# A change to a kernel

A Trainium2 kernel in raw Bass. Each change is traced through the code before it is run; then its result is given, and at the end why.

## The inputs

From the reference program:

~~~python
kernel_name = 'mk_gnn_preln_d1_gnn_r64_4a9130'
~~~

The reference program's inputs, by name, type and shape:

~~~text
x: float32 [50000, 256]
src: int32 [12500]
dst: int32 [12500]
edge_type_2: int32 [12500]
edge_weight: float32 [12500]
L0_gnn_W_src: float32 [256, 256]
L0_gnn_W_dst: float32 [256, 256]
L0_gnn_att_src: float32 [2, 8, 32]
L0_gnn_att_dst: float32 [2, 8, 32]
L0_gnn_bias: float32 [256]
L0_gnn_ln1_g: float32 [256]
L0_gnn_ln1_b: float32 [256]
L0_gnn_ln2_g: float32 [256]
L0_gnn_ln2_b: float32 [256]
L0_gnn_ffn_W1: float32 [1024, 256]
L0_gnn_ffn_b1: float32 [1024]
L0_gnn_ffn_W2: float32 [256, 1024]
L0_gnn_ffn_b2: float32 [256]
~~~

## The kernel

This version passes the check below. Parts that the changes do not touch are left out, as marked.

~~~python
from contextlib import ExitStack
import numpy as np
import concourse.bass as bass
from concourse import mybir
F32 = mybir.dt.float32
F32R = mybir.dt.float32r
I32 = mybir.dt.int32
ALU = mybir.AluOpType
ACT = mybir.ActivationFunctionType
AX = mybir.AxisListType.X
P = 128
TG = 4
GR = TG * P
HEADS = 8
# ... lines 15 to 17 left out
NODES = 50000
class Step:
    def __init__(self, k, off, turn=2):
        self.k, self.off, self.turn = k, off, turn
# ... lines 22 to 28 left out
    def before(self, bufs):
        return (self.turn // bufs) * self.k + self.off // bufs
    @property
    def half(self):
        return self.before(2)
    @property
    def par(self):
        return self.off % 2
    def exists(self, count):
        return not isinstance(self.n, int) or 0 <= self.n < count
def chunks(j):
    return [Step(j.k, 2 * j.off + q, 2 * j.turn) for q in range(2)]
def wait_count(eng, sem, count):
    if not (isinstance(count, int) and count <= 0):
        eng.wait_ge(sem, count)
# ... lines 44 to 55 stand in the diff
PLACE_AT = range(4, 49, 3)
RSTD_AT = (len(PLACE_AT) + 8, len(PLACE_AT) + 18, len(PLACE_AT) + 58)
STATS2_AT = 12
RELU2_AT = 26
def steps(eng, body, first, last, lo, hi, turn=2):
    for s in range(first, lo):
        body(Step(0, s, turn))
    if hi > lo:
        with eng.Fori(lo // turn, hi // turn) as k:
            for s in range(turn):
                body(Step(k, s, turn))
    for s in range(max(lo, hi), last):
        body(Step(0, s, turn))
def build(nc, x, ends_cols, next_cols, type_cols, weight_cols, dst_line, w_src_t, w_dst_t,
          att_src, att_dst, bias, g1, b1, g2, b2, g1_cols, b1_cols, w1_t, ffn_b1_cols, w2_t, ffn_b2, out):
    NROWS, D = x.shape
    NT = NODES // P + 1
    NG = (NT + TG - 1) // TG
    NR = NT * P
    NCH = next_cols.shape[1]
    EP = NCH * P
    BW = EP // BLOCKS
    NPAIR = NCH // 2
    C = D // HEADS
    KC = D // P
    F = w1_t.shape[1]
    MF = F // P
    SC = 2 * HEADS
    WV = D + 2 * SC
    EMPTY = EP + NCH
    SQ = 32
    QS = P // SQ
# ... lines 88 to 94 stand in the diff
    s_type = nc.dram_tensor("s_type", (EP, 1), I32, kind="Internal").ap()
    s_weight = nc.dram_tensor("s_weight", (EP, 1), I32, kind="Internal").ap()
    h_rows = [nc.dram_tensor(f"h_rows_{i}", (GR, D), F32, kind="Internal").ap() for i in range(2)]
    z_rows = [nc.dram_tensor(f"z_rows_{i}", (GR, D), F32, kind="Internal").ap() for i in range(2)]
    x_tiles = x[0:NR].rearrange("(p t) d -> p t d", p=P)
    out_tiles = out[0:NR].rearrange("(p t) d -> p t d", p=P)
    line_row = line.rearrange("e o -> o e")
    with ExitStack() as ctx:
        def sb(name, shape, dt=F32):
            return ctx.enter_context(nc.sbuf_tensor(name, shape, dt))
        def sem(name):
            return ctx.enter_context(nc.semaphore(name))
# ... lines 107 to 110 left out
        ident = sb("ident", [P, P])
        ones, eps, unread = (sb(name, [P, 1]) for name in ("ones", "eps", "unread"))
        rows = sb("rows", [P, 6, D])
        hidden_bias = sb("hidden_bias", [P, MF])
        minus_half = sb("minus_half", [P, 2 * TG])
# ... lines 116 to 121 stand in the diff
        h = sb("h", [P, 2, TG, D])
        stat = sb("stat", [P, TG, 6])
# ... lines 124 to 132 left out
        arena = sb("arena", [P, ARENA])
        used = [0]
        def part(dims, dt=None):
            n = int(np.prod(dims))
            a = arena[:, used[0]:used[0] + n]
            used[0] += n
            assert used[0] <= ARENA
            if dt is not None:
                a = a.bitcast(dt)
            if len(dims) == 2:
                a = a.rearrange("p (a b) -> p a b", a=dims[0])
            if len(dims) == 3:
                a = a.rearrange("p (a b c) -> p a b c", a=dims[0], b=dims[1])
            return a
        edge_ends = part([NCH, 2], I32)
        src_i, dst_i = edge_ends[:, :, 0], edge_ends[:, :, 1]
        next_i, type_i = part([NCH], I32), part([NCH], I32)
        ew, type_1, type_0, last = (part([NCH]) for _ in range(4))
        dst_f = part([NCH + 1])
# ... lines 152 to 158 stand in the diff
        line_ch = part([P + 2], I32)
        line_f = part([P + 2])
        bounds = part([3, NCH])
        firsts, lasts, befores = (bounds[:, n, :] for n in range(3))
        up, down = part([NCH]), part([NCH])
        starts_here, whole, fin_keep, gin_keep = (part([NCH]) for _ in range(4))
        fin_new, gin_new, fin, gin = (part([NCH]) for _ in range(4))
        in_first, in_last, not_first, not_last = (part([P]) for _ in range(4))
        reset_f, reset_b, keep_f, keep_b = (part([P]) for _ in range(4))
        edge_max, edge_sum = part([2, HEADS]), part([2, HEADS])
        minus_dst = part([NCH])
        fix_row = part([NCH], I32)
# ... lines 171 to 173 left out
        base = part([4, D])
        msg_late = arena[:, edges_end:edges_end + (SB - SBN) * 2 * D].rearrange("p (a b) -> p a b", b=D)
        assert edges_end + (SB - SBN) * 2 * D <= used[0]
        both = part([2 * NCH, HEADS])
        alpha, own = both[:, 0:NCH, :], both[:, NCH:2 * NCH, :]
        soft = part([NCH, HEADS])
        records_at = used[0]
        cand, scan_a, scan_b = (part([HEADS, P]) for _ in range(3))
        prob = part([2 * HEADS, P])
        rec_out = arena[:, records_at:records_at + 2 * RO * D].rearrange("p (a b) -> p a b", a=2 * RO)
# ... lines 184 to 190 stand in the diff
        used[0] = edges_end
        w_src, w_dst = part([KC, D]), part([KC, D])
# ... lines 193 to 196 left out
        all_dst, all_num = part([EP], I32), part([BW], I32)
# ... lines 198 to 221 left out
        ps_t, ps_x, ps_f, ps_a = pb("ps_t"), pb("ps_x"), pb("ps_f"), pb("ps_a")
        (weights_in, rows_in, cols_in, consts, setup_step, hidden_in, hidden_pe, hidden_made, proj_hi_ready, weights_split, line_in,
         flag_sum, flag_pe, flag_done, all_in, num_ready, rank_step, ranked, moved_copied, sorted_out, sorted_in, in_order,
# ... lines 225 to 231 stand in the diff
         x_res_ready, res_part, res_ready, f_done, act_hi_ready, act_f_ready, act_lo_ready, act_used,
         h_stored, z_stored, h_quarters, z_quarters, h_turned, z_turned,
         u_ready, u_stats, u_prepared, u_scaled, out_step, out_ready) = (sem(n) for n in """
         weights_in rows_in cols_in consts setup_step hidden_in hidden_pe hidden_made proj_hi_ready weights_split line_in
         flag_sum flag_pe flag_done all_in num_ready rank_step ranked moved_copied sorted_out sorted_in in_order
# ... lines 237 to 243 stand in the diff
         x_res_ready res_part res_ready f_done act_hi_ready act_f_ready act_lo_ready act_used
         h_stored z_stored h_quarters z_quarters h_turned z_turned
         u_ready u_stats u_prepared u_scaled out_step out_ready""".split())
        def sem_pair(name):
            return [sem(f"{name}_{i}") for i in range(2)]
        rec_in, stored = (sem_pair(n) for n in ("rec_in", "stored"))
# ... lines 250 to 256 stand in the diff
            return a.to_broadcast(dims)
        def records_stored(eng):
            for i in range(RO):
                eng.wait_ge(agg_stored[i], 16 * ((NPAIR + RO - 1 - i) // RO))
        def loaded(j):
            b = j.off % SB
            return msg_soon[:, 2 * b:2 * b + 2, :] if b < SBN else msg_late[:, 2 * (b - SBN):2 * (b - SBN) + 2, :]
        def load_ends(eng, c):
            to = 2 * (NPAIR - ENDS_KEPT)
            eng.dma_start(fix_ends[c:to:2, :, :], sums[0:EP].rearrange("(j p c) d -> c j p d", p=P, c=2)[c][0:NPAIR - ENDS_KEPT, 0:P:P - 1, :]).then_inc(fix_in, 16)
# ... lines 267 to 276 left out
        def front_stats(eng, f):
            wait_count(eng, x_stats, TG * f.n)
            for t in range(TG):
                eng.bn_stats(stat[:, t, :], xb[:, f.off % XB, t, :]).then_inc(stat_step, 1)
            eng.wait_ge(stat_step, TG * f.n + TG)
            eng.sem_inc(dve_gate, 1)
            for t in range(TG):
                eng.bn_aggr(mv[:, f.off % 4, t, :], stat[:, t, :]).then_inc(x_stats, 1)
# ... lines 285 to 332 left out
        def front_project(eng, f, t, c1):
            if t == 0:
                eng.wait_ge(xt_lo, KC * f.n + KC)
            if t < 2:
                wait_count(eng, xs_out, 2 * (f.n - 1) + 1)
                to = ps_x[:, t, 0:c1]
            else:
                wait_count(eng, msg_made, 2 * (f.n - 2) + t - 1)
                wait_count(eng, xs_out, 2 * (f.n - 1))
                to = (ps_f if f.par == 0 else ps_a)[:, t - 2, 0:c1]
# ... lines 343 to 354 left out
        def _(sp):
            sp.dma_start(edge_ends.rearrange("p c o -> p (c o)"), ends_cols).then_inc(cols_in, 16)
            sp.dma_start(next_i, next_cols).then_inc(cols_in, 16)
# ... lines 358 to 377 left out
            sp.wait_ge(in_order, 1)
            sp.dma_start(line_ch[0:NCH, :], bass.AP(line.tensor, 0, [[P, NCH], [1, P + 2]])).then_inc(line_ch_in, 16)
# ... lines 380 to 387 stand in the diff
                    sp.wait_ge(h_ready, TG * (NPAIR - NB + g.n + 1))
                wait_count(sp, nh_ready, TG * (g.n - NB + 1))
                sp.sem_inc(sp_gate, 1)
                wait_count(sp, x_res_ready, g.n - NB + 1)
                sp.dma_start(xb[:, b, 0:tiles(g), :], x_tiles[:, bass.ds(TG * g.n, tiles(g)), :]).then_inc(x_in[b], 16)
            def pair(j):
# ... lines 394 to 396 left out
                sp.dma_start(msgs.rearrange("(j p c) d -> j p c d", p=P, c=2)[j.n],
                             msg_out[:, j.off % MB, :, :]).then_inc(msg_stored[j.off % MB], 16)
# ... lines 399 to 404 stand in the diff
                    return
                b = j.off % SB
# ... lines 407 to 412 left out
                wait_count(sp, agg_done, j.n + 1 - SB)
                sp.dma_start(loaded(j), msgs.rearrange("(j p c) d -> j p c d", p=P, c=2)[j.n]).then_inc(msg_loaded[b // 2], 16)
            def sum_pair(j):
                load_pair(j + SB - 1)
                if not j.exists(NPAIR):
# ... lines 418 to 429 stand in the diff
                sp.wait_ge(stored_n, 16 * (n + 1))
                wait_count(sp, turned, n)
                for q in range(QS):
                    sp.dma_start(to[SQ * q:SQ * q + SQ, :, :], rows_n[n % 2].rearrange("(j n) (q e) -> q n j e", n=SQ, q=QS)[q]).then_inc(landed, 16)
            def nodes(i):
# ... lines 435 to 443 left out
                if o.exists(NG):
                    sp.wait_ge(out_ready, o.n + 1)
                    sp.dma_start(out_tiles[:, bass.ds(TG * o.n, tiles(o)), :], ob[:, o.par, 0:tiles(o), :]).then_inc(stored[o.par], 16)
# ... lines 447 to 451 left out
        def _(pool):
            pool.memset(ident[:, :], 0.0).then_inc(consts, 1)
            pool.memset(ones[:, :], 1.0).then_inc(consts, 1)
            pool.memset(eps[:, :], EPS).then_inc(consts, 1)
            pool.memset(minus_half[:, :], -0.5).then_inc(consts, 1)
            pool.memset(node_rows[:, :], EMPTY).then_inc(empty_set, 1)
            pool.iota(target_i, pattern=[[P, NCH]], base=0, channel_multiplier=1).then_inc(consts, 1)
# ... lines 459 to 466 stand in the diff
                               pattern=[[1, NCH]], channel_multiplier=-1).then_inc(consts, 1)
            pool.affine_select(out=lower, in_=bounds[:, 1, :], compare_op=ALU.is_gt, fill=0.0, base=0,
                               pattern=[[-1, NCH]], channel_multiplier=1).then_inc(consts, 1)
# ... lines 470 to 472 left out
            disorder = pool.value_load(flag_i[0:1, 0:1], min_val=0, max_val=EP)
            with pool.If(disorder > 0):
                pool.wait_ge(weights_split, 2 * KC)
                pool.dma_start(all_dst, line_row[0:1, 1:EP + 1].to_broadcast([P, EP])).then_inc(all_in, 16)
                pool.iota(all_num, pattern=[[1, BW]], base=0, channel_multiplier=0).then_inc(num_ready, 1)
# ... lines 478 to 480 left out
                with pool.Fori(0, NCH) as c:
                    for n, a in enumerate((rank_i, rank1_i, src_i, dst_i, type_i, ew.bitcast(I32))):
                        pool.tensor_copy(moved[:, n:n + 1], a[:, bass.ds(c, 1)]).then_inc(moved_copied, 1)
# ... lines 484 to 490 left out
                for to, of in ((src_i, s_src), (dst_i, line[1:EP + 1]), (next_i, line[2:EP + 2]), (type_i, s_type),
                               (ew.bitcast(I32), s_weight)):
                    pool.dma_start(to, of.rearrange("(c p) o -> p (c o)", p=P), allow_slow_non_contiguous=True).then_inc(sorted_in, 16)
                pool.wait_ge(sorted_in, 16 * 5)
            pool.memset(flag_f, 0.0).then_inc(in_order, 1)
            def gather(j):
                if not j.exists(NPAIR):
                    return
                b = j.off % XB
                for t in range(TG):
                    wait_count(pool, h_ready, TG * (j.n - XB) + t + 1)
                    at = edge_ends[:, 2 * j.n + t % 2, 1 - t // 2:2 - t // 2]
                    pool.indirect_dma_start(xb[:, b, t, :], None, x,
                                            bass.IndirectOffsetOnAxis(ap=at, axis=0)).then_inc(gathered[b], 16)
# ... lines 505 to 515 stand in the diff
                pool.tensor_tensor(n_rstd[:, g.par, :], n_var[:, g.par, :], minus_half[:, 0:TG], ALU.pow).then_inc(n_pow, 1)
                pool.wait_ge(n_pow, g.n + 1)
                pool.tensor_tensor(n_shift[:, g.par, :], n_mm[:, g.par, :], n_rstd[:, g.par, :], ALU.mult).then_inc(n_scaled, 1)
            def pair(j):
                gather(j)
# ... lines 521 to 532 stand in the diff
                pool.sem_inc(pool_gate, 1)
                for t in range(tiles(g)):
                    at = node_rows[:, TG * g.n + t:TG * g.n + t + 1]
                    pool.indirect_dma_start(rec[:, g.par, t, :], None, sums,
                                            bass.IndirectOffsetOnAxis(ap=at, axis=0)).then_inc(rec_in[g.par], 16)
            def first_rstd(n):
# ... lines 539 to 542 left out
                pool.tensor_tensor(y_shift, y_mm, y_rstd, ALU.mult).then_inc(y_scaled, 1)
# ... lines 544 to 546 left out
            def input_residual(n):
                b = node_buf(n)
                pool.wait_ge(x_in[b], 16 * (n.before(NB) + 1))
                wait_count(pool, out_ready, n.n - NB + 1)
                pool.tensor_tensor(x_res[:, n.off % NB], xb[:, b, :, :], wide(rows[:, 4:5, :], [P, TG, D]), ALU.add).then_inc(x_res_ready, 1)
            def first_residual(n):
                pool.wait_ge(z_ready, n.n + 1)
                wait_count(pool, u_ready, 2 * (n.n - 1))
                if n.n == 0:
                    for t in range(TG):
                        ins = pool.tensor_tensor(by_quarter(res[:, n.par, t, :]), by_half(z[:, t, :]), by_quarter(rows[:, 1, :]), ALU.mult)
                    ins.then_inc(res_part, 1)
                else:
                    pool.tensor_tensor(res[:, n.par], z, wide(rows[:, 1:2, :], [P, TG, D]), ALU.mult).then_inc(res_part, 1)
                pool.wait_ge(res_part, n.n + 1)
                pool.tensor_tensor(res[:, n.par], res[:, n.par], wide(rows[:, 2:3, :], [P, TG, D]), ALU.add).then_inc(res_ready, 1)
            def input_lo(a):
                pool.wait_ge(nt_hi, KC * a.n + KC)
                pool.tensor_tensor(xt[1][:, :, :], h_t, xt[0][:, :, :].bitcast(F32), ALU.subtract).then_inc(nt_lo, KC)
            def z_rest(n):
                pool.wait_ge(zt_hi, KC * n.n + KC)
                pool.tensor_tensor(zt[1][:, n.par, :, :], z_t, zt[0][:, n.par, :, :].bitcast(F32), ALU.subtract).then_inc(zt_lo, KC)
# ... lines 569 to 592 left out
            pool.wait_ge(rec_made, 1)
            input_residual(Step(0, 0, 4))
            pool.wait_ge(eq_ready, NPAIR)
            input_residual(Step(0, 1, 4))
# ... lines 597 to 603 stand in the diff
        @block.scalar
        def _(act):
            act.dma_start(w_src, w_src_t.rearrange("(k p) n -> p k n", p=P)).then_inc(weights_in, 16)
# ... lines 607 to 613 stand in the diff
            for k in range(KC):
                act.wait_ge(setup_step, 8 * k + 8)
# ... lines 616 to 644 left out
            def input_relu(a):
# ... lines 646 to 648 left out
                for t in range(TG):
                    to, of = h[:, a.par, t, :], xb[:, node_buf(a), t, :]
# ... lines 651 to 683 left out
            def first_norm(n):
# ... lines 685 to 688 left out
                for t in range(TG):
                    to, of = z[:, t, :], y[:, t, :]
# ... lines 691 to 693 left out
            def z_hi(n):
# ... lines 695 to 699 left out
                for k in range(KC):
                    act.wait_ge(zt_turned, KC * n.n + k + 1)
                    act.copy(zt[0][:, n.par, k, :], ps_t[:, k, :]).then_inc(zt_hi, 1)
# ... lines 703 to 725 left out
                    input_relu(Step(0, 2, 4))
            act.wait_ge(masks_made, 1)
# ... lines 728 to 739 stand in the diff
        @block.vector
        def _(dve):
            def link(ins, s, n):
# ... lines 743 to 751 stand in the diff
            dve.wait_ge(weights_in, 16 * 6)
            n = 0
            for k in range(KC):
                for v in range(4):
                    w = w_src if v < 2 else w_dst
                    link(dve.tensor_tensor(att_prod, w[:, k, :], att[:, v, :], ALU.mult), setup_step, n + 1)
                    link(dve.tensor_reduce(proj_f[:, k, v * HEADS:(v + 1) * HEADS], att_prod.rearrange("p (h c) -> p h c", h=HEADS),
                                           AX, ALU.add), setup_step, n + 2)
                    n += 2
            for c0, c1, of in ((0, D, w_src), (D, WV, proj_f)):
                for k in range(KC):
                    dve.wait_ge(proj_hi_ready, k + 1 if c0 == 0 else KC + k + 1)
                    dve.tensor_tensor(proj[1][:, k, c0:c1], of[:, k, :], proj[0][:, k, c0:c1].bitcast(F32), ALU.subtract).then_inc(weights_split, 1)
            def ffn_scale():
                dve.wait_ge(rows_in, 16 * (7 + 2 * QS))
                for k in range(KC):
                    dve.tensor_scalar(w1[:, k, :], w1[:, k, :], g1_col[:, k:k + 1], None, ALU.mult).then_inc(setup_step, 1)
                dve.tensor_tensor(rows[:, 2, :], rows[:, 2, :], rows[:, 5, :], ALU.add).then_inc(setup_step, 1)
                for q in range(QS):
                    for k in range(KC):
                        p, c = slice(SQ * q, SQ * q + SQ), SQ * (KC * q + k)
                        dve.tensor_tensor(w_lift[p, k, c:c + SQ], w_lift[p, k, c:c + SQ], ident[p, p], ALU.add).then_inc(setup_step, 1)
            def ffn_lo():
                dve.wait_ge(proj_hi_ready, 4 * KC + 1)
                for k in range(KC):
                    dve.tensor_tensor(lift[1][:, k, :], w_lift[:, k, :], lift[0][:, k, :].bitcast(F32), ALU.subtract).then_inc(weights_split, 1)
# ... lines 778 to 784 stand in the diff
                dve.wait_ge(all_in, 16)
                dve.wait_ge(num_ready, 1)
                with dve.Fori(0, NCH) as c:
                    ops = 3 * BLOCKS + 1
                    mine, num = dst_f[:, bass.ds(c + 1, 1)], number_f[:, bass.ds(c, 1)]
                    for q in range(BLOCKS):
# ... lines 791 to 794 left out
                        dve.tensor_scalar(cmp_b, all_num, float(q * BW), num, ALU.add, ALU.is_lt).then_inc(rank_step, 1)
                        dve.wait_ge(rank_step, ops * c + 3 * q + 3)
                        dve.scalar_tensor_tensor(out=cmp_a, in0=all_dst[:, at], scalar=mine, in1=cmp_b, op0=ALU.is_equal,
                                                 op1=ALU.mult, accum_out=counts[:, 2 * q + 1:2 * q + 2]).then_inc(rank_step, 1)
                    dve.wait_ge(rank_step, ops * c + 3 * BLOCKS + 1)
                    dve.tensor_reduce(rank_f[:, bass.ds(c, 1)], counts, AX, ALU.add).then_inc(rank_step, 1)
# ... lines 801 to 804 left out
            dve.tensor_copy(dst_f[:, 1:NCH + 1], dst_i).then_inc(target_step, 1)
            dve.tensor_copy(type_1, type_i).then_inc(target_step, 1)
            dve.tensor_tensor(last, dst_i, next_i, ALU.not_equal).then_inc(target_step, 1)
# ... lines 808 to 816 stand in the diff
                dve.wait_ge(xs_out, 2 * j.n + 2)
                for q in range(2):
                    dve.scalar_tensor_tensor(out=msg_out[:, j.off % MB, q, :], in0=src[:, q, 0:D], scalar=ew[:, 2 * j.n + q:2 * j.n + q + 1],
                                             in1=base[:, 2 * j.par + q, :], op0=ALU.mult, op1=ALU.subtract).then_inc(msg_made, 1)
            def input_stats(g):
                b = node_buf(g)
                dve.wait_ge(x_in[b], 16 * (g.before(NB) + 1))
# ... lines 824 to 832 left out
                dve.tensor_scalar(n_mm[:, g.par, :], n_mv[:, :, 0], -1.0, None, ALU.mult).then_inc(n_prepared, 1)
            def pair(j):
                if (j + 3).exists(NPAIR):
                    dve.wait_ge(gathered[(j + 3).off % XB], 64 * ((j + 3).before(XB) + 1))
# ... lines 837 to 848 left out
                if j.n == -2:
# ... lines 850 to 853 left out
                    dve.tensor_tensor(hidden_bias[:, :], hidden_bias[:, :], ps_a[:, 1, 0:MF], ALU.add).then_inc(hidden_made, 1)
# ... lines 855 to 874 left out
            C = slice(0, NCH)
# ... lines 876 to 887 left out
            def masks_limits():
                settle()
                step(dve.memset(keep_f[C, 0:1], 0.0))
                step(dve.memset(keep_b[C, P - 1:P], 0.0))
                step(dve.tensor_tensor(up[C], up[C], upper[C], ALU.mult))
                step(dve.tensor_tensor(down[C], down[C], lower[C], ALU.mult))
                step(dve.tensor_scalar(starts_here, starts_here, -BIG, None, ALU.mult))
                step(dve.tensor_scalar(whole, whole, -BIG, None, ALU.mult))
                step(dve.tensor_scalar(not_first[C], in_first[C], BIG, -BIG, ALU.mult, ALU.add))
# ... lines 897 to 902 stand in the diff
                step(dve.tensor_tensor(gin_keep[:, 0:NCH - 1], starts_here[:, 1:NCH], whole[:, 1:NCH], ALU.add))
# ... lines 904 to 909 stand in the diff
                step(dve.tensor_tensor(fin_new, firsts, befores, ALU.is_equal))
                step(dve.tensor_tensor(gin_new, firsts, dst_f[:, 1:NCH + 1], ALU.is_equal))
                step(dve.tensor_tensor(fin, fix_row, place_i, ALU.subtract))
                settle()
                step(dve.tensor_tensor(fin_new, fin_new, gin_new, ALU.mult))
                settle()
                step(dve.tensor_tensor(fin, fin, fin_new, ALU.mult))
                settle()
                dve.tensor_tensor(place_i, fin, place_i, ALU.add).then_inc(place_ready, 1)
            t0, t1 = (wide(a.rearrange("p (c o) -> p c o", o=1), [P, NCH, HEADS]) for a in (type_0, type_1))
# ... lines 920 to 944 left out
            C = slice(0, NCH)
            def scan(to, mask, of, first, op0, op1, turn=1):
                for hd in range(HEADS):
                    dve.tensor_tensor_scan(to[C, hd, ::turn], mask[C, ::turn], of[C, hd, ::turn], first, op0, op1).then_inc(scan_step, 1)
# ... lines 949 to 974 left out
            dve.tensor_tensor(own_p[C], turned(ps_x), scan_b[C], ALU.subtract).then_inc(diff_ready, 1)
# ... lines 976 to 982 left out
            for n, a in enumerate((in_first, in_last)):
                for hd in range(HEADS):
                    dve.scalar_tensor_tensor(out=own_p[C, hd, :], in0=a[C], scalar=edge_sum[C, n, hd:hd + 1], in1=own_p[C, hd, :],
                                             op0=ALU.mult, op1=ALU.add).then_inc(scan_step, 1)
# ... lines 987 to 989 left out
            dve.tensor_tensor(edge_p[C], edge_p[C], scan_a[C], ALU.mult).then_inc(coef_ready, 1)
            for k in range(2):
                dve.wait_ge(coef_turned, k + 1)
                dve.tensor_copy(alpha.rearrange("p c h -> p h c")[:, 4 * k:4 * k + 4, :],
                                ps_t[:, k, :].rearrange("p (h e) -> p h e", h=4)[:, :, 0:NCH]).then_inc(coef_out, 1)
            dve.wait_ge(coef_out, 2)
            def weigh(j):
                b = j.off % SB
                dve.wait_ge(msg_loaded[b // 2], 32 * j.before(SB) + (32 if (j - j.n % 2 + 1).exists(NPAIR) else 16))
                m = loaded(j).rearrange("p c (h d) -> p c h d", h=HEADS)
                dve.tensor_tensor(m, m, alpha[:, 2 * j.n:2 * j.n + 2, :].rearrange("p c (h o) -> p c h o", o=1).to_broadcast([P, 2, HEADS, D // HEADS]),
                                  ALU.mult).then_inc(vals_ready, 1)
            def record(j):
                dve.wait_ge(agg_done, j.n + 1)
                wait_count(dve, agg_stored[j.off % RO], 16 * j.before(RO))
                dve.tensor_tensor(rec_out[:, 2 * (j.off % RO):2 * (j.off % RO) + 2, :], ps_a[:, j.par, :].rearrange("p (c d) -> p c d", c=2),
                                  wide(rows[:, 0:1, :], [P, 2, D]), ALU.add).then_inc(rec_made, 1)
            def sum_pair(j):
# ... lines 1008 to 1010 left out
                    record(j - 1)
                if j.n - 2 in TURN_AT:
# ... lines 1013 to 1018 stand in the diff
                dve.sem_inc(dve_gate, 1)
                for k in range(2):
# ... lines 1021 to 1023 left out
            def first_stats(n):
# ... lines 1025 to 1034 left out
                dve.tensor_scalar(y_mm, y_mv[:, :, 0], -1.0, None, ALU.mult).then_inc(y_prepared, 1)
            def turn(n, landed, of, to, turned):
                dve.wait_ge(landed, 64 * (n + 1))
                dve.transpose(to.rearrange("p k n -> p (k n)"), of.rearrange("p j (k f) -> p k j f", k=KC)).then_inc(turned, 1)
            def turn_input(a):
                wait_count(dve, nt_lo, KC * a.n)
# ... lines 1041 to 1044 left out
            def input_lo(a):
                for k in range(KC):
                    dve.wait_ge(nt_hi, KC * a.n + k + 1)
                    dve.tensor_tensor(xt[1][:, k, :], ps_t[:, k, :], xt[0][:, k, :].bitcast(F32), ALU.subtract).then_inc(nt_lo, 1)
            def z_rest(n):
                for k in range(KC):
                    dve.wait_ge(zt_hi, KC * n.n + k + 1)
                    dve.tensor_tensor(zt[1][:, n.par, k, :], ps_t[:, k, :], zt[0][:, n.par, k, :].bitcast(F32),
                                      ALU.subtract).then_inc(zt_lo, 1)
# ... lines 1054 to 1075 left out
            def finish(o):
# ... lines 1077 to 1080 left out
                for t in range(TG):
                    ins = dve.scalar_tensor_tensor(out=ob[:, o.par, t, :], in0=u[:, t, :], scalar=u_rstd[:, t:t + 1],
# ... lines 1083 to 1090 left out
            def nodes(i):
# ... lines 1092 to 1128 left out
                if on and front:
                    lift_add(a)
# ... lines 1131 to 1148 stand in the diff
                for k in range(KC):
                    ins = pe.matmul(ps_a[:, 1, m:m + 1], w1[:, k, m * P:(m + 1) * P], b1_col[:, k:k + 1],
# ... lines 1151 to 1176 left out
            pe.transpose(ps_f[0:HEADS, 0, P:P + NCH], scan_b[0:NCH, :, P - 1], ident[0:NCH, 0:NCH]).then_inc(ends_turned, 1)
            pe.wait_ge(carry_ready, 2)
            pe.transpose(ps_f[0:NCH, 1, 0:HEADS], fin[0:HEADS, :], ident[0:HEADS, 0:HEADS])
            pe.transpose(ps_f[0:NCH, 1, HEADS:2 * HEADS], gin[0:HEADS, :], ident[0:HEADS, 0:HEADS]).then_inc(carry_turned, 1)
            pe.wait_ge(sums_ready, 1)
            pe.matmul(ps_f[0:NCH, 0, 0:HEADS], up[0:NCH, :], scan_b[0:NCH, :, P - 1], start=True, stop=True, skip_group_check=True)
            pe.matmul(ps_f[0:NCH, 0, HEADS:2 * HEADS], down[0:NCH, :], scan_b[0:NCH, :, 0], start=True, stop=True, skip_group_check=True).then_inc(sums_carried, 1)
# ... lines 1184 to 1222 left out
            def ffn2_piece(i, m):
# ... lines 1224 to 1226 left out
                for t in range(tiles(i)):
# ... lines 1228 to 1230 left out
                    to = acc(i)[:, t // 2, (t % 2) * D:(t % 2 + 1) * D]
# ... lines 1232 to 1242 left out
            def lift_tile(a, t):
                if t >= tiles(a):
                    return
                if t == 0:
                    pe.wait_ge(nt_lo, KC * a.n + KC)
                if t % 2 == 0:
                    wait_count(pe, y_made, 2 * a.n - 1 + t // 2)
                to = ps_x[:, t // 2, (t % 2) * D:(t % 2 + 1) * D]
# ... lines 1251 to 1257 left out
            def turn_z(n, front):
                pe.wait_ge(z_ready, n.n + 1)
                pe.wait_ge(nt_lo, KC * (n + front).n + KC)
# ... lines 1261 to 1264 left out
            def nodes(i):
                o, n, a = i - 1, i + 1, i + 2
                back, on, norm, front = o.exists(NG), i.exists(NG), n.exists(NG), a.exists(NG)
                for m in range(MF):
# ... lines 1269 to 1279 left out
                    if m in (5, 6) and front and on:
                        lift_tile(a, 2 * m - 10)
# ... lines 1282 to 1290 stand in the diff
           L0_gnn_ffn_W2, L0_gnn_ffn_b2):
    import concourse.bacc as bacc
# ... lines 1293 to 1336 left out
~~~

## The check

Each version is built for the chip and then run in the instruction-level simulator with its race detector on. The run must end, and the outputs must be finite and agree with the reference within bounds. A version can fail by a data race, a semaphore race, a deadlock, NaN or inf, wrong values, a read of memory that it has not written, or a refusal by the build. The simulator fills memory that was never written with NaN and refuses most reads of bytes that still belong to an earlier tile.

## Change 1, to the kernel above

~~~diff
--- before.py
+++ after.py
@@ -44,12 +44,12 @@
 AB = 4
 LAG = 2
 XB = 4
-RB = 4
 MB = 4
 SB = 20
 SBN = 6
 RO = 4
 ENDS_KEPT = 4
+ENDS_PE = 2
 SPLITS = 9
 NB = 4
 TURN_AT = (1, 8)
@@ -88,7 +88,7 @@
     NQ = GR // SQ
     assert D == KC * P and NODES < NR <= NROWS and NCH % 2 == 0 and NCH < P and EP % BLOCKS == 0 and NPAIR > max(RELU2_AT, PLACE_AT[-1]) and NCH > RSTD_AT[2] and D == 2 * P and QS * KC * SQ == D
     sums = nc.dram_tensor("sums", (EP + NCH + P, D), F32, kind="Internal").ap()
-    row_of = [nc.dram_tensor(f"row_of_{i}", (NROWS + P, 1), I32, kind="Internal").ap() for i in range(RB)]
+    row_of = nc.dram_tensor("row_of", (NROWS + EP, 1), I32, kind="Internal").ap()
     msgs = nc.dram_tensor("msgs", (EP, D), F32, kind="Internal").ap()
     line = nc.dram_tensor("line", (EP + 2, 1), I32, kind="Internal").ap()
     s_src = nc.dram_tensor("s_src", (EP, 1), I32, kind="Internal").ap()
@@ -116,6 +116,8 @@
         node_rows = sb("node_rows", [P, NT], I32)
         xt = [sb(f"xt_{n}", [P, KC, GR], F32R) for n in ("hi", "lo")]
         zt = [sb(f"zt_{n}", [P, 2, KC, GR], F32R) for n in ("hi", "lo")]
+        with nc.sbuf_tensor("ends_at", [P, 2 * ENDS_PE, NCH], F32) as ends_at:
+            pass
         act_hi = sb("act_hi", [P, AB, GR], F32R)
         act_lo = sb("act_lo", [P, AB, GR], F32R)
         xb = sb("xb", [P, XB, TG, D])
@@ -152,7 +154,7 @@
         target_f = part([NCH])
         records = part([NCH, 2], I32)
         target_i, place_i = records[:, :, 0], records[:, :, 1]
-        trash, flag_f = part([1]), part([1])
+        flag_f = part([1])
         flag_i = part([1], I32)
         g1_col, b1_col = part([KC]), part([KC])
         upper, lower = part([NCH]), part([NCH])
@@ -184,7 +186,6 @@
         assert 2 * RO * D <= 2 * HEADS * P
         fix_ends = prob[:, 0:4, :].rearrange("p (a h) e -> p a (h e)", a=2)
         fix_rec = prob[:, 4:6, :].rearrange("p h e -> p (h e)")
-        other_rows = prob[:, 6:2 * HEADS, :].rearrange("p h e -> p (h e)")[:, 0:(RB - 1) * NT].bitcast(I32).rearrange("p (b t) -> p b t", b=RB - 1)
         edge_p, own_p = prob[:, 0:HEADS, :], prob[:, HEADS:2 * HEADS, :]
         distance, eq = part([4, P]), part([4, P])
         msg_soon = part([2 * SBN, D])
@@ -225,7 +226,7 @@
          cols_ready, rows_cleared, empty_set, empty_stored, stat_step, x_stats, x_root, x_pow, x_rstd, x_scaled,
          h_ready, xt_turned, xt_hi, xt_lo, xs_done, xs_out, msg_made, alpha_ready, alpha_turned, alpha_copied, line_ch_in, bounds_step, bounds_turned, mask_step, masks_made,
          scan_step, ends_ready, ends_turned, carry_ready, carry_turned, diff_ready, exp_ready, sums_ready, sums_carried, coef_ready, coef_turned, coef_out,
-         vals_ready, line_turned, distance_made, eq_ready, agg_done, rec_made, fix_in, fix_step, fix_pe, fix_made, fix_stored, target_ready, place_ready, target_step, node_rows_set,
+         vals_ready, line_turned, distance_made, eq_ready, agg_done, rec_made, ends_cleared, ends_made, fix_in, fix_step, fix_pe, fix_made, fix_stored, target_ready, place_ready, target_step, node_rows_set,
          sp_gate, pool_gate, dve_gate, node_rows_in,
          n_stats, n_prepared, n_pow, n_scaled, nh_ready, nt_turned, nt_hi, nt_lo, lifted,
          y_made, y_stats, y_prepared, y_pow, y_scaled, z_ready, zt_turned, zt_hi, zt_lo,
@@ -237,7 +238,7 @@
          cols_ready rows_cleared empty_set empty_stored stat_step x_stats x_root x_pow x_rstd x_scaled
          h_ready xt_turned xt_hi xt_lo xs_done xs_out msg_made alpha_ready alpha_turned alpha_copied line_ch_in bounds_step bounds_turned mask_step masks_made
          scan_step ends_ready ends_turned carry_ready carry_turned diff_ready exp_ready sums_ready sums_carried coef_ready coef_turned coef_out
-         vals_ready line_turned distance_made eq_ready agg_done rec_made fix_in fix_step fix_pe fix_made fix_stored target_ready place_ready target_step node_rows_set
+         vals_ready line_turned distance_made eq_ready agg_done rec_made ends_cleared ends_made fix_in fix_step fix_pe fix_made fix_stored target_ready place_ready target_step node_rows_set
          sp_gate pool_gate dve_gate node_rows_in
          n_stats n_prepared n_pow n_scaled nh_ready nt_turned nt_hi nt_lo lifted
          y_made y_stats y_prepared y_pow y_scaled z_ready zt_turned zt_hi zt_lo
@@ -250,7 +251,7 @@
         msg_stored = [sem(f"msg_stored_{i}") for i in range(MB)]
         agg_stored = [sem(f"agg_stored_{i}") for i in range(RO)]
         x_in = [sem(f"x_in_{i}") for i in range(NB)]
-        rows_stored = [sem(f"rows_stored_{i}") for i in range(RB)]
+        rows_stored = sem("rows_stored")
         gathered = [sem(f"gathered_{i}") for i in range(XB)]
         msg_loaded = [sem(f"msg_loaded_{i}") for i in range(SB // 2)]
         def wide(a, dims):
@@ -380,8 +381,7 @@
             sp.wait_ge(empty_set, 1)
             sp.wait_ge(rows_in, 16 * (7 + 2 * QS))
             sp.dma_start(sums[EMPTY:EMPTY + P, :], rows[:, 0, :]).then_inc(empty_stored, 16)
-            for i in range(RB):
-                sp.dma_start(row_of[i][0:NR, :].rearrange("(p t) o -> p (t o)", p=P), node_rows[:, :]).then_inc(rows_cleared, 16)
+            sp.dma_start(row_of[0:NR, :].rearrange("(p t) o -> p (t o)", p=P), node_rows[:, :]).then_inc(rows_cleared, 16)
             def load_nodes(g):
                 b = node_buf(g)
                 if g.n < NB:
@@ -399,6 +399,12 @@
                 g = j.n - (NPAIR - NB - 2)
                 if 0 <= g < NB:
                     load_nodes(Step(0, g, 4))
+                if j.n == 20:
+                    sp.wait_ge(masks_made, 1)
+                    for i in range(2 * ENDS_PE):
+                        c = NCH - 2 * ENDS_PE + i
+                        sp.dma_start(ends_at[0:1, i, :], ident[c:c + 1, 0:NCH]).then_inc(ends_made, 16)
+                        sp.dma_start(ends_at[P - 1:P, i, :], up[c:c + 1, :]).then_inc(ends_made, 16)
             steps(sp, pair, 0, NPAIR, *PAIR_LOOP)
             def load_pair(j):
                 if not j.exists(NPAIR):
@@ -418,12 +424,14 @@
                     return
                 b = 2 * (j.off % RO)
                 sp.wait_ge(rec_made, j.n + 1)
-                if j.n >= NPAIR - ENDS_KEPT:
+                if NPAIR - ENDS_KEPT <= j.n < NPAIR - ENDS_PE:
+                    sp.wait_ge(ends_cleared, 2)
                     for c in range(2):
                         sp.dma_start(fix_ends[2 * j.n + c:2 * j.n + c + 1, :, :], rec_out[0:P:P - 1, b + c, :]).then_inc(fix_in, 16)
                 sp.dma_start(sums[0:EP].rearrange("(j p c) d -> j p c d", p=P, c=2)[j.n],
                              rec_out[:, b:b + 2, :]).then_inc(agg_stored[j.off % RO], 16)
             steps(sp, sum_pair, 1 - SB, NPAIR, *SUM_LOOP)
+            sp.wait_ge(fix_pe, 1)
             def quarters(n, tile, rows_n, stored_n, landed, turned, to):
                 wait_count(sp, landed, 64 * (n - 1))
                 sp.dma_start(rows_n[n % 2].rearrange("(t p) d -> p t d", p=P), tile).then_inc(stored_n, 16)
@@ -459,8 +467,7 @@
             pool.iota(place_i.rearrange("p (j c) -> p j c", c=2), pattern=[[2 * P, NPAIR], [1, 2]], base=0, channel_multiplier=2).then_inc(consts, 1)
             pool.iota(fix_row, pattern=[[1, NCH]], base=EP, channel_multiplier=0).then_inc(consts, 1)
             pool.memset(bounds, 1.0).then_inc(consts, 1)
-            pool.iota(flag_i, pattern=[[1, 1]], base=NROWS, channel_multiplier=1).then_inc(consts, 1)
-            pool.wait_ge(consts, 9)
+            pool.wait_ge(consts, 8)
             pool.affine_select(out=ident[:, :], in_=ident[:, :], compare_op=ALU.not_equal, fill=1.0, base=0,
                                pattern=[[-1, P]], channel_multiplier=1).then_inc(consts, 1)
             pool.affine_select(out=upper, in_=bounds[:, 0, :], compare_op=ALU.is_gt, fill=0.0, base=0,
@@ -505,11 +512,9 @@
             def place(c):
                 if c.n in RSTD_AT:
                     input_rstd(Step(0, RSTD_AT.index(c.n), 4))
-                b = c.off % RB
-                wait_count(pool, rows_stored[b], 16 * c.before(RB))
                 pool.sem_inc(pool_gate, 1)
-                pool.indirect_dma_start(row_of[b], bass.IndirectOffsetOnAxis(ap=records[:, c.n, 0:1], axis=0),
-                                        records[:, c.n, 1:2], None).then_inc(rows_stored[b], 16)
+                pool.indirect_dma_start(row_of, bass.IndirectOffsetOnAxis(ap=records[:, c.n, 0:1], axis=0),
+                                        records[:, c.n, 1:2], None).then_inc(rows_stored, 16)
             def input_rstd(g):
                 pool.wait_ge(n_prepared, 2 * g.n + 2)
                 wait_count(pool, nh_ready, TG * (g.n - 1))
@@ -521,12 +526,12 @@
                 if j.n == PLACE_AT[0]:
                     pool.wait_ge(target_ready, 1)
                     pool.wait_ge(place_ready, 1)
-                    pool.wait_ge(rows_cleared, 16 * RB)
+                    pool.wait_ge(rows_cleared, 16)
                 if j.n in PLACE_AT:
                     place(Step(0, PLACE_AT.index(j.n), NCH))
             pool.wait_ge(in_order, 1)
             steps(pool, pair, 0, NPAIR, *PAIR_LOOP)
-            steps(pool, place, len(PLACE_AT), NCH, NCH, NCH, RB)
+            steps(pool, place, len(PLACE_AT), NCH, NCH, NCH, 4)
             def gather_records(g):
                 wait_count(pool, rec_in[g.par], 64 * g.half)
                 wait_count(pool, y_made, 2 * (g.n - 1))
@@ -597,7 +602,7 @@
             records_stored(pool)
             pool.wait_ge(empty_stored, 16)
             pool.wait_ge(fix_stored, 16)
-            pool.wait_ge(node_rows_set, RB - 1)
+            pool.wait_ge(node_rows_in, 16)
             for g in range(2):
                 gather_records(Step(0, g, 4))
             steps(pool, nodes, -1, NG + 1, *NODE_LOOP)
@@ -607,7 +612,7 @@
             act.dma_start(w_dst, w_dst_t.rearrange("(k p) n -> p k n", p=P)).then_inc(weights_in, 16)
             for n, a in enumerate((att_src[0:1], att_src[1:2], att_dst[0:1], att_dst[1:2])):
                 act.dma_start(att[:, n, :], a.to_broadcast([P, D])).then_inc(weights_in, 16)
-            act.wait_ge(consts, 12)
+            act.wait_ge(consts, 11)
             act.wait_ge(weights_in, 16 * 6)
             for k in range(KC):
                 act.copy(proj[0][:, k, 0:D], w_src[:, k, :]).then_inc(proj_hi_ready, 1)
@@ -728,12 +733,11 @@
             steps(act, sum_pair, 0, NPAIR, *SUM_LOOP)
             for k in range(NPAIR - ENDS_KEPT - RO, NPAIR - ENDS_KEPT):
                 act.wait_ge(agg_stored[k % RO], 16 * (k // RO + 1))
+            act.wait_ge(ends_cleared, 2)
             for c in range(2):
                 load_ends(act, c)
-            for i in range(RB):
-                act.wait_ge(rows_stored[i], 16 * ((NCH + RB - 1 - i) // RB))
-            for to, of in zip([node_rows[:, :]] + [other_rows[:, i, :] for i in range(RB - 1)], row_of):
-                act.dma_start(to, of[0:NR, :].rearrange("(p t) o -> p (t o)", p=P)).then_inc(node_rows_in, 16)
+            act.wait_ge(rows_stored, 16 * NCH)
+            act.dma_start(node_rows[:, :], row_of[0:NR, :].rearrange("(p t) o -> p (t o)", p=P)).then_inc(node_rows_in, 16)
             act.wait_ge(fix_made, 1)
             act.dma_start(sums[EP:EP + NCH, :], fix_rec[0:NCH, :]).then_inc(fix_stored, 16)
             steps(act, nodes, -1, NG, *NODE_LOOP)
@@ -743,9 +747,8 @@
                 ins.then_inc(s, 1)
                 dve.wait_ge(s, n)
             dve.wait_ge(cols_in, 16 * 4)
-            dve.wait_ge(consts, 12)
-            link(dve.tensor_copy(trash, flag_i), flag_sum, 1)
-            link(dve.tensor_tensor(target_f, dst_i, next_i, ALU.is_gt), flag_sum, 2)
+            dve.wait_ge(consts, 11)
+            link(dve.tensor_tensor(target_f, dst_i, next_i, ALU.is_gt), flag_sum, 1)
             dve.tensor_reduce(flag_f, target_f, AX, ALU.add).then_inc(flag_sum, 1)
             dve.wait_ge(flag_pe, 1)
             dve.tensor_copy(flag_i[0:1, :], ps_a[0:1, 0, 0:1]).then_inc(flag_done, 1)
@@ -778,7 +781,7 @@
                 for k in range(KC):
                     dve.tensor_tensor(ffn1[1][:, k, :], w1[:, k, :], ffn1[0][:, k, :].bitcast(F32), ALU.subtract).then_inc(weights_split, 1)
                 dve.tensor_tensor(ffn2[1][:, :, :], w2, ffn2[0][:, :, :].bitcast(F32), ALU.subtract).then_inc(weights_split, 1)
-            link(dve.tensor_copy(dst_f[:, 1:NCH + 1], dst_i), flag_sum, 4)
+            link(dve.tensor_copy(dst_f[:, 1:NCH + 1], dst_i), flag_sum, 3)
             disorder = dve.value_load(flag_i[0:1, 0:1], min_val=0, max_val=EP)
             with dve.If(disorder > 0):
                 dve.tensor_copy(number_f, target_i).then_inc(rank_step, 1)
@@ -808,9 +811,10 @@
             dve.wait_ge(target_step, 3)
             dve.tensor_scalar(type_0, type_1, -1.0, 1.0, ALU.mult, ALU.add).then_inc(cols_ready, 1)
             link(dve.tensor_scalar(minus_dst, dst_f[:, 1:NCH + 1], -1.0, None, ALU.mult), target_step, 4)
-            link(dve.tensor_scalar(target_f, dst_f[:, 1:NCH + 1], trash, None, ALU.subtract), target_step, 5)
-            link(dve.tensor_tensor(target_f, target_f, last, ALU.mult), target_step, 6)
-            dve.tensor_scalar(target_i, target_f, trash, None, ALU.add).then_inc(target_ready, 1)
+            link(dve.tensor_scalar(gin, target_i, float(NROWS), None, ALU.add), target_step, 5)
+            link(dve.tensor_tensor(target_f, dst_f[:, 1:NCH + 1], gin, ALU.subtract), target_step, 6)
+            link(dve.tensor_tensor(target_f, target_f, last, ALU.mult), target_step, 7)
+            dve.tensor_tensor(target_i, target_f, gin, ALU.add).then_inc(target_ready, 1)
             def message(j):
                 src = ps_f if j.par == 0 else ps_a
                 wait_count(dve, msg_stored[j.off % MB], 16 * j.before(MB))
@@ -897,6 +901,7 @@
                 step(dve.tensor_scalar(not_last[C], in_last[C], BIG, -BIG, ALU.mult, ALU.add))
             def masks_carried():
                 settle()
+                dve.memset(ends_at[:, :, :], 0.0).then_inc(ends_cleared, 1)
                 step(dve.tensor_scalar(reset_f[C], keep_f[C], BIG, -BIG, ALU.mult, ALU.add))
                 step(dve.tensor_scalar(reset_b[C], keep_b[C], BIG, -BIG, ALU.mult, ALU.add))
                 step(dve.tensor_tensor(fin_keep[:, 1:NCH], starts_here[:, 1:NCH], whole[:, 0:NCH - 1], ALU.add))
@@ -904,6 +909,7 @@
                 step(dve.memset(fin[0:HEADS, 0:1], -BIG))
                 step(dve.memset(gin[0:HEADS, NCH - 1:NCH], -BIG))
                 settle()
+                dve.wait_ge(ends_cleared, 1)
                 dve.sem_inc(masks_made, 1)
             def places():
                 dve.wait_ge(bounds_step, 2)
@@ -1013,6 +1019,8 @@
                     input_lo(Step(0, TURN_AT.index(j.n - 2), 4))
                 if j.n == STATS2_AT:
                     input_stats(Step(0, 2, 4))
+                if j.n == 2:
+                    dve.memset(fix_ends[P // 2:NCH], 0.0).then_inc(ends_cleared, 1)
             def lift_add(n):
                 wait_count(dve, z_ready, n.n)
                 dve.wait_ge(rec_in[n.par], 64 * n.half + 16 * tiles(n))
@@ -1131,18 +1139,15 @@
                 if on:
                     act_rest(i, 7)
             steps(dve, sum_pair, 0, NPAIR + 1, *SUM_LOOP)
-            dve.wait_ge(fix_in, 16 * (2 + 2 * ENDS_KEPT))
+            dve.wait_ge(fix_in, 16 * (2 + 2 * (ENDS_KEPT - ENDS_PE)))
             dve.tensor_tensor(fix_ends[C, 1, :], fix_ends[C, 1, :], rows[C, 0, :], ALU.subtract).then_inc(fix_step, 1)
             dve.wait_ge(fix_pe, 1)
-            dve.tensor_tensor(fix_rec[C], ps_a[C, 0, 0:D], fix_ends[C, 0, :], ALU.add).then_inc(fix_made, 1)
-            dve.wait_ge(node_rows_in, 16 * RB)
-            for i in range(RB - 1):
-                link(dve.tensor_tensor(node_rows[:, :], node_rows[:, :], other_rows[:, i, :], ALU.min), node_rows_set, i + 1)
+            dve.tensor_tensor(fix_rec[C], ps_t[C, 0, 0:D], fix_ends[C, 0, :], ALU.add).then_inc(fix_made, 1)
             steps(dve, nodes, -1, NG + 1, *NODE_LOOP)
         @block.tensor
         def _(pe):
-            pe.wait_ge(consts, 12)
-            pe.wait_ge(flag_sum, 3)
+            pe.wait_ge(consts, 11)
+            pe.wait_ge(flag_sum, 2)
             pe.matmul(ps_a[0:1, 0, 0:1], flag_f, ones[:, :], start=True, stop=True).then_inc(flag_pe, 1)
             pe.wait_ge(hidden_in, 16 * (1 + 2 * QS))
             for m in range(MF):
@@ -1282,9 +1287,15 @@
                         lift_tile(a, 2 * m - 9)
             pe.wait_ge(weights_split, SPLITS)
             steps(pe, sum_pair, -1, NPAIR, *SUM_LOOP)
+            pe.wait_ge(ends_made, 16 * 4 * ENDS_PE)
+            pe.wait_ge(nt_lo, 2 * KC)
+            for k in range(ENDS_PE):
+                j = NPAIR - ENDS_PE + k
+                pe.wait_ge(rec_made, j + 1)
+                for q in range(2):
+                    pe.matmul(ps_t[0:NCH, 0, 0:D], ends_at[:, 2 * k + q, :], rec_out[:, 2 * (j % RO) + q, :], start=(k == 0 and q == 0), stop=False)
             pe.wait_ge(fix_step, 1)
-            pe.wait_ge(rec_made, NPAIR)
-            pe.matmul(ps_a[0:NCH, 0, 0:D], up[0:NCH, :], fix_ends[0:NCH, 1, :], start=True, stop=True).then_inc(fix_pe, 1)
+            pe.matmul(ps_t[0:NCH, 0, 0:D], up[0:NCH, :], fix_ends[0:NCH, 1, :], start=False, stop=True).then_inc(fix_pe, 1)
             steps(pe, nodes, -1, NG + 1, *NODE_LOOP)
 def kernel(x, src, dst, edge_type_2, edge_weight, L0_gnn_W_src, L0_gnn_W_dst, L0_gnn_att_src, L0_gnn_att_dst,
            L0_gnn_bias, L0_gnn_ln1_g, L0_gnn_ln1_b, L0_gnn_ln2_g, L0_gnn_ln2_b, L0_gnn_ffn_W1, L0_gnn_ffn_b1,
~~~

### Trace

1. The diff, in order.
 - Constants: `RB` goes, `ENDS_PE = 2` arrives.
 - DRAM: four `row_of` tensors become one of `NROWS + EP` rows.
 - SBUF: `ends_at` [P, 4, NCH] F32 is opened and closed just before `act_hi`.
 - Arena: `trash` and `other_rows` go.
 - Semaphores: `ends_cleared`, `ends_made` added; four `rows_stored` become one.
 - SP: one clearing store; eight small DMAs at pair 20; `fix_ends` stores only for two pairs; a wait on `fix_pe`.
 - Pool: eight constants before the selects; scatters without a slot wait; a wait on `node_rows_in`.
 - Act: consts 11, `ends_cleared` 2, `rows_stored` 16*NCH, one load.
 - DVE: renumbered `flag_sum`, trash rows built in `gin`, two memsets, fix read from `ps_t`, no min merge.
 - PE: four matmuls plus the `up` matmul in `ps_t` bank 0.

2. Constants count. Pool increments `consts` for ident, ones, eps, minus_half, target_i, place_i, fix_row and bounds: 8, matching `wait_ge(consts, 8)`. Three `affine_select`s give 11, matching act, DVE and PE. `flag_i` loses its iota, but `tensor_copy(flag_i[0:1, :], ...)` writes the only element that the printed `value_load` lines read. `flag_sum` runs 1 (is_gt), 2 (reduce), 3 (dst_f copy); PE waits 2 and the link waits 3. These close.

3. Trash rows. `target_i` holds p + 128c from the iota. `gin` = that + NROWS, waited at `target_step` 5. `target_f = dst - gin` (6), times `last` (7), then plus `gin`. With last = 1 the result is dst; with last = 0 it is NROWS + p + 128c. The largest is NROWS + EP - 1, the last row of `row_of`. VectorE arithmetic is fp32, but these values lie far below 2^24. `gin` belongs to no other pending reader here; `masks_carried` sets `gin[0:HEADS, NCH - 1:NCH]` later on the same engine.

4. Scatter overlap. Is dropping `wait_count(pool, rows_stored[b], ...)` a write-write race? The Trainium skill's DMA page says that two DMAs on one queue are not ordered. Before, trash row NROWS + p could be repeated by several DMAs on a buffer. Now each non-last edge has its own row, and each dst has one last edge in the sorted list, so no two scatters name the same row. By bytes there is no conflict. A detector that charged a scatter with the whole destination would object; the printed lines do not show one. Clearing precedes scattering: `pool.wait_ge(rows_cleared, 16)` with one DMA. Reading follows all of it: NCH scatters give 16*NCH, and act waits exactly that full total. No partial count is used.

5. `node_rows`. Its memset gives EMPTY, the clearing DMA reads it, and the reload follows `rows_stored`, which follows `rows_cleared` through pool. Pool waits `node_rows_in` 16 before `gather_records`. A node without an edge keeps EMPTY, and with one `row_of` the merge by min is not needed. No printed wait uses `node_rows_set` any more.

6. `ends_at` placement. It shares bytes with the start of `act_hi`: 4*NCH*4 is under 2048 bytes per partition against 8192 for `act_hi`. Does an `act_hi` write come before PE reads `ends_at`? Act starts nodes after `fix_made`, and DVE starts after waiting on `fix_pe`. Pool starts nodes after `fix_stored`, itself after `fix_made`. So node work comes after the reads. Any setup use of `act_hi` lies in omitted lines; no printed one conflicts. The space is reused, not added.

7. `ends_at` contents. `dve.memset(ends_at[:, :, :], 0.0)` raises `ends_cleared` to 1, DVE waits for it, then `masks_made` rises. SP waits `masks_made` at pair 20 and writes partitions 0 and 127 of slots 0 to 3. `up` was finished before the opening `settle()` of `masks_carried`; `ident` was complete when DVE passed consts 11. Count: 4 slots × 2 DMAs × 16 = 128, against `16 * 4 * ENDS_PE` = 128. Every other partition is zero.

8. Can SP's wait at pair 20 close a cycle? SP then stops storing messages, and DVE can run only about MB = 4 pairs further. The call site of `masks_carried` is left out. Its prerequisite `line_ch` is loaded by SP before the loop, while `places`, also on `bounds_step`, must be finished for pool's pair 4. `places` uses `fin` as scratch, so the -BIG memset should follow it. The printed lines show no cycle, but the exact pair is not visible.

9. Arithmetic of the fix. Previously out[m] = sum over k of up[k,m]*(last_k - bias) + first_m. Now for the last four chunks c, slot i adds ident[c,m]*rec[0] + up[c,m]*rec[127]. `fix_ends` is zero in those rows; the subtraction makes slot 1 equal to -bias, and the `up` matmul adds -up[c,m]*bias. The sums agree. k=0 takes j = NPAIR-2 with chunks NCH-4 and NCH-3; k=1 takes NPAIR-1. The slots `2*k+q` match `c = NCH - 4 + i`.

10. `fix_ends` zeroing. `fix_ends[P // 2:NCH]` starts at 64, a quadrant start. The assertion NCH > 73 puts NCH-4 above 64, so all four rows are covered. It lies over `edge_p`; DVE first passed `coef_turned` 2 and `coef_out` 2, so the PE reads are over. The loaders of rows under NCH-4 wait `ends_cleared` 2, on act before `load_ends` and on SP before its stores. Pairs NPAIR-4 and NPAIR-3 give 4 DMAs and act gives 2: 96 in all, against `16 * (2 + 2 * 2)` = 96. The memset at `j.n == 2` needs a literal step, as the adjacent test `j.n - 2 in TURN_AT` does for 3 and 10.

11. PSUM. Does `ps_t` bank 0 have another user? Softmax copies ended at `coef_out` 2. Input turns 0 and 1 end with DVE `nt_lo`, which follows act's `nt_hi`; PE waits `2 * KC` = 4. The first matmul has start=True, the next three and the `up` matmul start=False, with the same NCH × 256 outputs and nothing between them. By the Trainium skill's PSUM page, that clears once and then accumulates. The later `turn_z(0)` waits `z_ready`, which descends from pool's `fix_stored`, act's `fix_made` and DVE's read. DVE reads one PSUM operand only. Operands are all F32 and NCH < 128.

12. `rec_out` lifetime. Pairs NPAIR-2 and NPAIR-1 are never overwritten by `record`. PE waits `rec_made` j + 1. Arena reuse in nodes is held by SP's new `fix_pe` wait, act's and DVE's waits, and pool's `fix_stored`. Is there a cycle through SP's `fix_pe` wait? `fix_pe` needs `fix_in`, `ends_made`, `rec_made` and `nt_lo` 4; SP issued its share of each earlier. The old `rec_made` NPAIR wait is covered by k=1.

13. Weighing. No certain fault was found. The riskiest new access is the set of unordered scatters into one `row_of`, closed by unique rows from `gin` and the total wait `rows_stored` 16*NCH. After it come the shared bytes of `ends_at` and the pair-20 wait, whose far ends are partly unprinted. The forecast is a pass, with a data race as the main alternative.

Verdict before the run: it passes the check (chance of passing: 73 in 100).

### Result

The version passed the check. It also gave the right result on a Trainium2 chip.

## Why change 1 passed

A near version failed with a data race:

~~~text
RaceCondition: Single-core race (core 0)
WRITE(arena) without proper synchronization with prior op READ(arena) which is PE instruction #1857, but this WRITE is only synchronized with PE instructions through #1854. The current op is SDMA packets on HWDGE queue of SP (qSPDynamicHW) engines 0,1,2,3,4,5,6,7,8,9,10,11,12,13,14,15 (#196 on engine 0).
Prior Instruction I-28349 :  PE Matmult wait:S[rec_made]>=49 out=[dt.float32@ps_t_set:[[1024, 98], [1, 256]]] in=[dt.float32@arena_set+14293:[[23552, 128], [1, 256]], dt.float32@ends_at_set+196:[[392, 128], [1, 98]]] start_tensor_calc=False stop_tensor_calc=False tile_size=(128, 128) tile_position=(0, 0) 
[cut]
~~~

From that version to this one:

~~~diff
--- before.py
+++ after.py
@@ -432,4 +432,5 @@
                              rec_out[:, b:b + 2, :]).then_inc(agg_stored[j.off % RO], 16)
             steps(sp, sum_pair, 1 - SB, NPAIR, *SUM_LOOP)
+            sp.wait_ge(fix_pe, 1)
             def quarters(n, tile, rows_n, stored_n, landed, turned, to):
                 wait_count(sp, landed, 64 * (n - 1))
~~~

The weakest point is the lifetime of `rec_out`. PE now multiplies it directly with `pe.matmul(ps_t[0:NCH, 0, 0:D], ends_at[:, 2 * k + q, :], rec_out[:, 2 * (j % RO) + q, :], ...)`, so its arena bytes are live until those matmuls end.

The near version lacked only `sp.wait_ge(fix_pe, 1)` between the sum loop and the node work. Its message names an arena write on SP's queue against a Matmult that waits `rec_made` 49. The `ends_at` offset 196 with row length 98 is slot 2, hence k = 1, q = 0, j = 48. Since 48 % 4 = 0, that operand is the first `rec_out` slot. The write was synchronized with PE only through #1854, not #1857. The message is cut and does not name the DMA's source line; a `quarters` load into its `to` tile is likely.

`fix_pe` rises on the `up` matmul, the last of the five. PE matmuls complete in program order (skill page), so one wait covers all of PE's reads of `rec_out`. SP's own inputs to that chain were issued earlier, so no cycle forms. The deciding rule, from the message and the code, is that a DMA may overwrite bytes that another engine reads only after a semaphore orders it behind that engine's last read of them. Before the change no printed PE line read `rec_out`.

The trace in hindsight. The forecast was right. Step 12 decided it: it names "SP's new `fix_pe` wait" as holding the arena reuse, and finds no cycle through it. Step 13 ranked the scatters into one `row_of` first, whereas the near run broke on `rec_out`. The recounted values hold: `consts` 11, `ends_made` 128, `fix_in` 96, `nt_lo` 4. Step 8 rested on the unprinted call site of `masks_carried` and a guess about the order of `places`; step 6 left setup use of `act_hi` open. The pass settles for the simulator that neither fails and that the detector accepts the scatters in step 4. The chip run gave the right result but proves no ordering.

To carry over. When a matmul starts reading a buffer that only DMAs read before, check every queue that later reuses those arena bytes for a wait that orders it, directly or through other engines' waits, behind that matmul's completion, or behind that of a later matmul of the same engine.
